# A change to a kernel

A Trainium2 kernel in Tile for eight cores. Each change is traced through the code before it is run; then its result is given, and at the end why.

## The inputs

From the reference program:

~~~python
kernel_name = 'mk_macaron_d1_jaxref_r8_542a7a'
_drawn_inputs = setup_float32
def setup_float32(seed: int=0):
    np.random.seed(seed)
    _w = jnp.asarray
    def _L0_attn_setup():
        import jax, jax.numpy as jnp
        import numpy as np
        B, L, D, H = (4, 128, 128, 16)
        HD = D // H
        MAX_LEN = 128
        SCALE = HD ** 0.5
        def _rel_idx(seq_len):
            r = jnp.arange(seq_len)
            dist = r[None, :] - r[:, None]
            return jnp.clip(dist, -MAX_LEN, MAX_LEN) + MAX_LEN
        key = jax.random.key(0)
        ks = jax.random.split(key, 7)
        sd = 1.0 / np.sqrt(D)
        x = jax.random.normal(ks[0], (B, L, D), dtype=jnp.float32)
        Wq = jax.random.normal(ks[1], (D, D), dtype=jnp.float32) * sd
        Wk = jax.random.normal(ks[2], (D, D), dtype=jnp.float32) * sd
        Wv = jax.random.normal(ks[3], (D, D), dtype=jnp.float32) * sd
        Wo = jax.random.normal(ks[4], (D, D), dtype=jnp.float32) * sd
        pek = jax.random.normal(ks[5], (2 * MAX_LEN + 1, HD), dtype=jnp.float32) / np.sqrt(HD)
        pev = jax.random.normal(ks[6], (2 * MAX_LEN + 1, HD), dtype=jnp.float32) / np.sqrt(HD)
        return {'x': x, 'Wq': Wq, 'Wk': Wk, 'Wv': Wv, 'Wo': Wo, 'pek': pek, 'pev': pev}
    _L0_attn_in = _L0_attn_setup()
    def _L0_ffn_setup():
        import jax, jax.numpy as jnp
        import numpy as np
        B, S, D = (4, 512, 128)
        DD = 4 * D
        N_EXPERTS = 8
        CAPACITY = 1.0
        LN_EPS = 1e-05
        key = jax.random.key(0)
        ks = jax.random.split(key, 8)
        s1 = 1.0 / np.sqrt(D)
        s2 = 1.0 / np.sqrt(DD)
        return {'x': jax.random.normal(ks[0], (B, S, D), jnp.float32), 'gate_w': jax.random.normal(ks[1], (N_EXPERTS, D), jnp.float32) * 0.02, 'ln_w': jnp.ones((D,), jnp.float32), 'ln_b': jnp.zeros((D,), jnp.float32), 'fc1s': jax.random.normal(ks[2], (N_EXPERTS, DD, D), jnp.float32) * s1, 'b1s': jax.random.normal(ks[3], (N_EXPERTS, DD), jnp.float32) * s1, 'fc2s': jax.random.normal(ks[4], (N_EXPERTS, D, DD), jnp.float32) * s2, 'b2s': jax.random.normal(ks[5], (N_EXPERTS, D), jnp.float32) * s2}
    _L0_ffn_in = _L0_ffn_setup()
    _d = {'L0_attn_x': _L0_attn_in['x'], 'L0_attn_Wq': _L0_attn_in['Wq'], 'L0_attn_Wk': _L0_attn_in['Wk'], 'L0_attn_Wv': _L0_attn_in['Wv'], 'L0_attn_Wo': _L0_attn_in['Wo'], 'L0_attn_pek': _L0_attn_in['pek'], 'L0_attn_pev': _L0_attn_in['pev'], 'L0_ffn_gate_w': _L0_ffn_in['gate_w'], 'L0_ffn_ln_w': _L0_ffn_in['ln_w'], 'L0_ffn_ln_b': _L0_ffn_in['ln_b'], 'L0_ffn_fc1s': _L0_ffn_in['fc1s'], 'L0_ffn_b1s': _L0_ffn_in['b1s'], 'L0_ffn_fc2s': _L0_ffn_in['fc2s'], 'L0_ffn_b2s': _L0_ffn_in['b2s']}
    _x0 = _d['L0_attn_x']
    _d['L0_attn_x'] = jax.random.normal(jax.random.fold_in(jax.random.key(0), 1), (16, 256, 128), dtype=_x0.dtype)
    del _x0
    return _d
def setup_float32(seed=0):
    import zlib
    import numpy as np
    out = dict(_drawn_inputs(seed))
    spreads = {'L0_ffn_ln_w': (1.0, 0.6), 'L0_ffn_ln_b': (0.0, 0.8)}
    factors = {'L0_ffn_b1s': 8.0, 'L0_ffn_b2s': 8.0}
    for name, (base, spread) in spreads.items():
        noise = np.random.default_rng([zlib.crc32(name.encode()), seed]).standard_normal(out[name].shape)
        drawn = base * np.exp(spread * noise) if base else spread * noise
        out[name] = jnp.asarray(drawn.astype(out[name].dtype))
    for name, factor in factors.items():
        out[name] = (out[name] * factor).astype(out[name].dtype)
    return out
def setup_inputs():
    return {k: jnp.asarray(v).astype(jnp.bfloat16) for k, v in setup_float32(0).items()}
~~~

## The kernel

This version passes the check below. Parts that the changes do not touch are left out, as marked.

~~~python
import numpy as np
import concourse.bass as bass
from concourse import mybir
F32 = mybir.dt.float32
F16 = mybir.dt.float16
BF = mybir.dt.bfloat16
ACT = mybir.ActivationFunctionType
ALU = mybir.AluOpType
AX = mybir.AxisListType
GROUPS = [list(range(8))]
EPS = 1e-5
ROUNDS = 6
WAYS = 17
STAGE = 3
# ... lines 15 to 23 left out
def bcast(ap, dim, n):
    return ap.unsqueeze(dim).broadcast_to(list(ap.shape[:dim]) + [n] + list(ap.shape[dim:]))
def setup(k):
    nc, tc, cst, stg, ps, ins = k.nc, k.tc, k.cst, k.stg, k.ps, k.ins
    k.x_sb = cst.tile([128, 4, 128], BF, name="x_sb")
    fc1n = stg.tile([128, 4, 128], BF, name="fc1n")
    fc2n = stg.tile([128, 512], BF, name="fc2n")
    gln = stg.tile([10, 128], BF, name="gln")
    b1n = stg.tile([8, 512], BF, name="b1n")
    b2n = stg.tile([8, 128], BF, name="b2n")
    wn = {n: stg.tile([128, 128], BF, name="n" + n) for n in ("Wq", "Wk", "Wv", "Wo")}
    ekn = stg.tile([128, 3, 2, 64], BF, name="ekn")
    pvn = stg.tile([128, 2048], BF, name="pvn")
# ... lines 37 to 44 left out
    for n in ("Wq", "Wk", "Wv", "Wo"):
        nc.sync.dma_start(out=wn[n][:], in_=ins["L0_attn_" + n][:, :])
    tab = nc.dram_tensor("pe_tab", [2, 391, 8], BF)
    for t, n in enumerate(("L0_attn_pek", "L0_attn_pev")):
# ... lines 49 to 51 left out
    k.idb = cst.tile([128, 128], BF, name="idb")
    nc.gpsimd.memset(k.idb[:], 0.0)
    nc.gpsimd.affine_select(k.idb[:], k.idb[:], pattern=[[-1, 128]], compare_op=ALU.not_equal, fill=1.0, base=0, channel_multiplier=1)
    k.idf = cst.tile([128, 128], F32, name="idf")
    nc.gpsimd.memset(k.idf[:], 0.0)
    nc.gpsimd.affine_select(k.idf[:], k.idf[:], pattern=[[-1, 128]], compare_op=ALU.not_equal, fill=1.0, base=0, channel_multiplier=1)
    k.blk = cst.tile([128, 128], F32, name="blk")
    nc.gpsimd.memset(k.blk[:], 1.0)
    bv = k.blk[:].rearrange("p (j s) -> p j s", s=8)
    nc.gpsimd.affine_select(bv, bv, pattern=[[-8, 16], [0, 8]], compare_op=ALU.is_ge, fill=0.0, base=0, channel_multiplier=1)
    nc.gpsimd.affine_select(bv, bv, pattern=[[8, 16], [0, 8]], compare_op=ALU.is_ge, fill=0.0, base=7, channel_multiplier=-1)
    hm = k.blk[:].rearrange("p (h s) -> p h s", s=8)[:, :, 0]
    k.hmr = stg.tile([128, 16], F32, name="hmr")
    nc.gpsimd.memset(k.hmr[:], 1.0)
    nc.gpsimd.affine_select(k.hmr[:], k.hmr[:], pattern=[[8, 16]], compare_op=ALU.is_ge, fill=0.0, base=-120, channel_multiplier=1)
    nc.gpsimd.affine_select(k.hmr[:], k.hmr[:], pattern=[[-8, 16]], compare_op=ALU.is_ge, fill=0.0, base=127, channel_multiplier=-1)
    jint = stg.tile([128, 1], mybir.dt.int32, name="jint")
    nc.gpsimd.iota(jint[:], pattern=[[0, 1]], base=8, channel_multiplier=1)
    k.mhalf = cst.tile([128, 8], F32, name="mhalf")
    nc.vector.memset(k.mhalf[:], -0.5)
    ones = stg.tile([128, 128], BF, name="ones")
    nc.vector.memset(ones[:], 1.0)
    k.ones1 = cst.tile([1, 128], F32, name="ones1")
    nc.vector.memset(k.ones1[:], 1.0)
# ... lines 76 to 89 stand in the diff
    gl = cst.tile([128, 10], F32, name="gl")
    k.gwB = cst.tile([128, 8], BF, name="gwB")
    k.gsum = cst.tile([128, 8], F32, name="gsum")
    k.gwT, k.lnT = gl[:, 0:8], gl[:, 8:10]
    def gate_consts():
        tg = ps.tile([128, 10], BF, name="tg", tag="sm")
        nc.tensor.transpose(tg[:], gln[:], k.idb[0:10, 0:10])
        nc.vector.tensor_copy(k.gwB[:], tg[:, 0:8])
        nc.vector.tensor_copy(gl[:], tg[:])
        gs = ps.tile([128, 8], F32, name="gs", tag="sm")
        nc.tensor.matmul(gs[:], lhsT=ones[:], rhs=k.gwB[:], start=True, stop=True)
        nc.vector.tensor_copy(k.gsum[:], gs[:])
    k.gate_consts = gate_consts
    def send1():
        cc, s1 = k.cc, k.sems.pop(0)
        i1 = cc.remote_dma_broadcast_einops(k.W1[:], w1[:], remote_sem=s1, repeat="R p f -> S p R f")
# ... lines 106 to 112 stand in the diff
        nc.scalar.copy(w2[:], t2[:].rearrange("p a f -> p (a f)"))
        cc, s2 = k.cc, k.sems.pop(0)
        i2 = cc.remote_dma_broadcast_einops(k.W2[:], w2[:], remote_sem=s2, repeat="R p f -> S p R f")
        cc.wait_inc(s2, i2, acquire=[k.W2[:]])
    k.send2 = send2
    def tables():
        k.sel = cst.tile([8, 128], F32, name="sel")
        nc.vector.tensor_copy(k.sel[:].rearrange("r (j s) -> r j s", s=8), bcast(k.idf[0:8, 0:8], 1, 16))
        k.b16 = cst.tile([128, 16], F16, name="b16")
        nc.vector.tensor_copy(k.b16[:], hm)
        nc.vector.tensor_scalar(jint[:], jint[:], 3, None, op0=ALU.logical_shift_right)
        jf = stg.tile([128, 1], F32, name="jf")
        nc.vector.tensor_copy(jf[:], jint[:])
        k.jst = cst.tile([128, ROUNDS], F32, name="jst")
        for r in range(ROUNDS):
            nc.vector.tensor_scalar(k.jst[:, r:r + 1], jf[:], float(WAYS) ** -(r + 1), None, op0=ALU.mult)
# ... lines 129 to 135 stand in the diff
        nc.vector.tensor_copy(k.b1T[:], tb1[:])
    k.biases = biases
    def tps(dst, src, rows, cols, tag="sm"):
        t = ps.tile([cols, rows], BF, name="tp", tag=tag)
        nc.tensor.transpose(t[:], src, k.idb[0:rows, 0:rows])
        nc.vector.tensor_copy(dst, t[:])
    def consts_a():
        im = stg.tile([32, 4], F32, name="im")
        nc.vector.tensor_reduce(im[:], k.idf[0:32, 0:32].rearrange("p (e i) -> p i e", i=4), axis=AX.X, op=ALU.max)
        b2p = ps.tile([32, 128], F32, name="b2p", tag="sm")
        rep = stg.tile([8, 32], BF, name="rep")
        nc.vector.tensor_copy(rep[:].rearrange("p (e i) -> p e i", i=4), bcast(k.idf[0:8, 0:8], 2, 4))
# ... lines 148 to 157 stand in the diff
        nc.vector.tensor_reduce(mr[:], k.hmr[:].rearrange("p (c m) -> p m c", m=8), axis=AX.X, op=ALU.max)
        k.mrev = cst.tile([128, 64], F32, name="mrev")
        nc.vector.tensor_copy(k.mrev[:].rearrange("p (q r) -> p q r", r=8), bcast(mr[:], 1, 8))
        k.bm = cst.tile([128, 2], F32, name="bm")
        nc.vector.tensor_reduce(k.bm[:], hm.rearrange("p (r b s) -> p b r s", b=2, s=2), axis=AX.XY, op=ALU.max)
        rbm = stg.tile([128, 8], F32, name="rbm")
        nc.vector.tensor_reduce(rbm[:], hm.rearrange("p (c s) -> p c s", s=2), axis=AX.X, op=ALU.max)
        hs = stg.tile([128, 16], F32, name="hs")
# ... lines 166 to 177 stand in the diff
            nc.sync.dma_start(out=ekn[:, :, c, :], in_=bass.AP(tensor=ta.tensor, offset=ta.offset, ap=[[8, 128], [1024, 3], [1, 64]]))
        nc.sync.dma_start(out=pvn[:], in_=bass.AP(tensor=ta.tensor, offset=ta.offset + 391 * 8 + 56, ap=[[8, 128], [1, 2048]]))
        k.PVS = cst.tile([128, 64, 33], BF, name="PVS")
# ... lines 181 to 191 stand in the diff
        t = ps.tile([128, 3, 128], BF, name="tek", tag="sm")
        for t_ in range(3):
# ... lines 194 to 212 stand in the diff
        k.nc.tensor.matmul(t[:], lhsT=k.idb[:], rhs=k.xT0[:].rearrange("p i t -> p (i t)"), start=True, stop=True, skip_group_check=True)
def stats(k, x, two):
    nc, wk = k.nc, k.wk
    st = wk.tile([128, 4, 6], F32, name="bst", tag="bst")
    mv = wk.tile([128, 4, 2], F32, name="bmv", tag="bmv")
    for i in range(4):
        nc.vector.bn_stats(st[:, i, :], x[:, i, :])
    for i in range(4):
        nc.vector.bn_aggr(mv[:, i, :], st[:, i, :])
    ve = wk.tile([128, 2, 4], F32, name="ve", tag="ve")
    nc.vector.tensor_scalar(ve[:, 0], mv[:, :, 1], EPS, None, op0=ALU.add)
    n = 1
    if two:
        nc.vector.scalar_tensor_tensor(ve[:, 1], ve[:, 0], EPS, mv[:, :, 1], op0=ALU.mult, op1=ALU.add)
        n = 2
    rs = wk.tile([128, 2, 4], F32, name="rs", tag="rs")
    for a in reversed(range(n)):
        nc.gpsimd.tensor_tensor(rs[:, a], ve[:, a], k.mhalf[:, 0:4], op=ALU.pow)
    return mv, rs
# ... lines 232 to 237 stand in the diff
    lg = ps.tile([128, 4, 8], F32, name="lg", tag="sm")
# ... lines 239 to 253 stand in the diff
        else:
# ... lines 255 to 268 stand in the diff
    sm = wk.tile([128, 4], F32, name="sm_", tag="sm_")
    nc.vector.tensor_reduce(sm[:], ex[:], axis=AX.X, op=ALU.add)
# ... lines 271 to 296 stand in the diff
    ljs = wk.tile([128, ROUNDS], F32, name="ljs", tag="ljs")
    w = wk.tile([128, 8, 4], F32, name="w", tag="w")
    wT = wk.tile([32, 128], BF, name="wT", tag="wT")
    def compare(r):
        jk = wk.tile([128, 512], BF, name="jk", tag="jk")
        nc.vector.tensor_scalar(jk[:], sr[:], th[:, r:r + 1], None, op0=ALU.is_ge, op1=ALU.add, accum_out=cn[:, r:r + 1])
        if r + 1 < ROUNDS:
            nc.vector.tensor_tensor(ljs[:, r:r + 1], lo[:, r:r + 1], k.jst[:, r + 1:r + 2], op=ALU.add)
    def spread():
        srp = ps.tile([128, 512], F32, name="srp", tag="sm")
        nc.tensor.matmul(srp[:], lhsT=k.sel[:], rhs=rcv[:], start=True, stop=True)
        nc.vector.tensor_copy(sr[:], srp[:])
        compare(0)
    def count(r):
        step = float(WAYS) ** -(r + 1)
        c = ps.tile([128, 16], F32, name="c", tag="sm")
        nc.tensor.matmul(c[:], lhsT=cn[:, r:r + 1].broadcast_to([128, 128]), rhs=k.b16[:], start=True, stop=True)
        ge = wk.tile([128, 16], F32, name="ge", tag="ge")
        nc.vector.tensor_scalar(ge[:], c[:], 511.5, None, op0=ALU.is_ge, op1=ALU.add, accum_out=n[:, r:r + 1])
        if r + 1 < ROUNDS:
            nc.vector.tensor_scalar(th[:, r + 1:r + 2], n[:, r:r + 1], step, ljs[:, r:r + 1], op0=ALU.mult, op1=ALU.add)
        nc.vector.tensor_scalar(lo[:, r + 1:r + 2], n[:, r:r + 1], step, lo[:, r:r + 1], op0=ALU.mult, op1=ALU.add)
        if r + 1 < ROUNDS:
            compare(r + 1)
        else:
            inc = cc.remote_dma_broadcast_einops(tr[:], lo[0:1, ROUNDS:ROUNDS + 1], remote_sem=st, repeat="R p c -> S p (R c)")
            cc.wait_inc(st, inc, acquire=[tr[:]])
    def weigh():
        tb = ps.tile([128, 8], F32, name="tb", tag="sm")
        nc.tensor.matmul(tb[:], lhsT=k.ones1[:], rhs=tr[:], start=True, stop=True)
        nc.vector.tensor_tensor(w[:], p[:], bcast(tb[:], 2, 4), op=ALU.is_ge)
        nc.vector.tensor_tensor(w[:], w[:], p[:], op=ALU.mult)
    def weigh_t():
        wTp = ps.tile([32, 128], F32, name="wTp", tag="sm")
        nc.tensor.transpose(wTp[:], w[:].rearrange("p e i -> p (e i)"), k.idf[:])
        nc.vector.tensor_copy(wT[:], wTp[:])
    oe = wk.tile([128, 8, 4, 128], BF, name="oe", tag="oe")
    os = wk.tile([128, 8, 4, 128], BF, name="os", tag="os")
    wb = [bcast(w[:, e, :], 2, 128) for e in range(8)]
    hs, hT, o = {}, {}, {}
    def up(u):
        e, f = u // 2, u % 2
        hs[u] = h = ps.tile([128, 2, 512], F32, name="h", tag="big")
        for j in range(2):
            a = 2 * f + j
            nc.tensor.matmul(h[:, j, :], lhsT=k.W1[:, e, 128 * a:128 * a + 128], rhs=yT[:], start=True, stop=True)
    def gelu(u):
        e, f = u // 2, u % 2
        if f == 0:
            hT[e] = wk.tile([128, 4, 512], BF, name="hT", tag="hT", bufs=3)
        for j in range(2):
            a = 2 * f + j
# ... lines 349 to 358 stand in the diff
                nc.tensor.matmul(o[e][:, i, :], lhsT=hT[e][:, a, i * 128:(i + 1) * 128], rhs=k.W2[:, e, 128 * a:128 * a + 128],
                                 start=(a == 0 and i == 0), stop=(a == 3), skip_group_check=True)
# ... lines 361 to 384 stand in the diff
        if u % 2 and e < 6:
            nc.vector.tensor_copy(oe[:, e], o[e])
        if u == 13:
            nc.vector.tensor_tensor(os[:, 6], o[6], wb[6], op=ALU.mult)
            for e in range(4):
                (nc.gpsimd if e < 2 else nc.vector).tensor_tensor(os[:, e], oe[:, e], wb[e], op=ALU.mult)
    for e in (4, 5):
        for i in range(4):
            nc.scalar.activation(os[:, e, i], oe[:, e, i], ACT.Copy, scale=w[:, e, i:i + 1])
    if first:
        nc.scalar.activation(k.warm[:], hT[7][0:1, 3, 0:1], ACT.Exp)
    acc = ps.tile([128, 512], F32, name="acc", tag="sm")
# ... lines 397 to 406 stand in the diff
def attention(k, x, x2T):
    nc, wk, ps = k.nc, k.wk, k.ps
    mv, rs = stats(k, x, False)
    x1p = ps.tile([128, 4, 128], F32, name="x1p", tag="sm")
# ... lines 411 to 417 stand in the diff
    xb = wk.tile([128, 4, 128], BF, name="xb", tag="yn")
    for i in range(4):
        if i % 2 == 0:
# ... lines 421 to 430 stand in the diff
    nc.scalar.copy(xTv[:, 1:4:2], tpx[:, 1:4:2])
    xh = xT[:].rearrange("d (b f q) -> d f b q", b=2, f=2)
    qp = ps.tile([128, 2, 256], F32, name="qp", tag="sm")
# ... lines 434 to 453 stand in the diff
        if eng == "v":
            nc.vector.tensor_scalar(QH[:, f, h], src, k.mcol[:, h:h + 1], None, op0=ALU.mult)
        else:
            nc.scalar.activation(QH[:, f, h], src, ACT.Copy, scale=k.mcol[:, h:h + 1])
# ... lines 458 to 473 stand in the diff
    for half in range(2):
        for kt in range(half + 1):
            P[half, kt] = wk.tile([128, 128, 32], BF, name="P%d%d" % (half, kt), tag="P", bufs=3)
    units = [(u, kt, t) for u in range(4) for kt in reversed(range(u // 2 + 1)) for t in range(2)]
    Ss = {}
    def scores(n):
        u, kt, t = units[n]
        q0 = 64 * u + 32 * t
        Ss[n] = S = ps.tile([128, 2, 512], F32, name="S", tag="big")
        Sc = S[:].rearrange("p c (q b h) -> p c b q h", b=2, h=8)
        for b in range(2):
            for c in range(2):
                nc.tensor.matmul(Sc[:, c, b], lhsT=KTv[64 * c:64 * c + 64, kt, b],
                                 rhs=QH[64 * c:64 * c + 64, u // 2, :, b, q0 % 128:q0 % 128 + 32].rearrange("p h q -> p q h"),
                                 start=(b == 0), stop=False, skip_group_check=True, tile_position=(64 * c, 0))
        for j in range(4):
            q = q0 + 8 * j
            w0 = 128 * kt - q + 255
            for c in range(2):
                nc.tensor.matmul(S[:, c, 128 * j:128 * j + 128], lhsT=k.EK[64 * c:64 * c + 64, w0:w0 + 128],
                                 rhs=QX[64 * c:64 * c + 64, q:q + 8].rearrange("p q b h -> p (q b h)"), start=False, stop=True,
                                 skip_group_check=True, tile_position=(64 * c, 0))
    def exps(n):
        u, kt, t = units[n]
        half = u // 2
        qh = 64 * (u % 2) + 32 * t
        Pt = P[half, kt][:, qh:qh + 32, :]
        nc.scalar.activation(Pt.rearrange("p q (b c h) -> p c (q b) h", b=2, c=2), Ss[n][:].rearrange("p c (x h) -> p c x h", h=8), ACT.Exp, scale=float(8.0 ** -0.5))
# ... lines 502 to 539 stand in the diff
            for r in range(4):
                for t in range(2):
                    nc.tensor.matmul(rc[:, b, :, r], lhsT=k.SelZ[:, 2 * r + b].rearrange("p h d -> p (h d)"), rhs=rh[:, t, 32 * half:32 * half + 32],
                                     start=(t == 0), stop=(t == 1), skip_group_check=True)
        rcs = wk.tile([128, 2, 128], F32, name="rcs", tag="rcs", bufs=2)
        (nc.vector.tensor_copy if half == 0 else nc.scalar.copy)(rcs[:], rc[:].rearrange("p b q r -> p b (q r)"))
        nc.vector.tensor_tensor(OT[:, :, 128 * half:128 * half + 128], O[half][:], rcs[:], op=ALU.mult)
# ... lines 547 to 553 stand in the diff
            nc.vector.tensor_copy(V4[:, :, :, h, 8 * h:8 * h + 8], vv[:, :, :, h, :])
    def heads1():
        nc.vector.tensor_copy(QT[:, 1], qp[:, 1])
        nc.vector.tensor_copy(KT[:, 1], kp[:, 1])
        for h in range(8):
            head(1, h, "v")
    after = {
# ... lines 561 to 570 stand in the diff
    for f in after[1]:
        f()
    for n in range(12):
        exps(n)
        if n + 2 < 12:
# ... lines 576 to 595 stand in the diff
        for i in range(2 * rp, 2 * rp + 2):
            nc.tensor.transpose(xo[:, i, :], x2T[:, i, :], k.idf[:])
    return xo
def kernel(tc, ins, outs):
    nc = tc.nc
    k = Ctx()
    k.nc, k.tc, k.ins = nc, tc, ins
    with (
        tc.tile_pool(name="cst", bufs=1) as cst,
        tc.tile_pool(name="stg", bufs=1) as stg,
        tc.tile_pool(name="wk", bufs=1) as wk,
        tc.tile_pool(name="ps", bufs=2, space=bass.MemoryType.PSUM) as ps,
    ):
        k.cst, k.stg, k.wk, k.ps = cst, stg, wk, ps
        k.W1 = cst.tile([128, 8, 512], BF, name="W1")
        k.W2 = cst.tile([128, 8, 512], BF, name="W2")
        k.rcv = [cst.tile([8, 512], F32, name="rcv%d" % t) for t in range(2)]
        k.tr = [cst.tile([1, 8], F32, name="tr%d" % t) for t in range(2)]
        every = [cst.tile([128, 8, 256], BF, name="every%d" % t) for t in range(2)]
        x1 = cst.tile([128, 4, 128], F32, name="x1")
        x2 = cst.tile([128, 4, 128], F32, name="x2")
        x2T = cst.tile([128, 4, 128], F32, name="x2T")
        x3 = cst.tile([128, 4, 128], BF, name="x3")
        k.QH = cst.tile([128, 4096], BF, name="QH")
        outsb = [k.W1[:], k.W2[:], every[0][:], every[1][:]] + [t[:] for t in k.rcv + k.tr]
# ... lines 621 to 628 stand in the diff
            setup(k)
# ... lines 630 to 636 stand in the diff
                nc.vector.tensor_copy(x3[:], (x1 if STAGE == 1 else x2)[:])
            sf = k.sems[-2:]
            for t in range(2):
                inc = cc.remote_dma_broadcast_einops(every[t][:], x3[:, 2 * t:2 * t + 2].rearrange("p t d -> p (t d)"), remote_sem=sf[t], repeat="R p f -> S p R f")
                cc.wait_inc(sf[t], inc, acquire=[every[t][:]])
        oa = outs[0][:, :, :]
        for t in range(2):
            of = bass.AP(tensor=oa.tensor, offset=oa.offset + 256 * t, ap=[[512, 128], [65536, 8], [1, 256]])
            for q in range(2):
                (nc.sync if q % 2 else nc.scalar).dma_start(out=of[:, 4 * q:4 * q + 4], in_=every[t][:, 4 * q:4 * q + 4])
~~~

## The check

Each version is built for the chip and then run in the instruction-level simulator with its race detector on. The run must end, and the outputs must be finite and agree with the reference within bounds. A version can fail by a data race, a semaphore race, a deadlock, NaN or inf, wrong values, a read of memory that it has not written, or a refusal by the build. The simulator fills memory that was never written with NaN and refuses most reads of bytes that still belong to an earlier tile. Tile gives a tile its slot at its first write; tiles of one tag take their slots in the order in which the code first writes them, while other ready work may be reordered; a deadlock over slots is found when the kernel is built.

## Change 1, to the kernel above

~~~diff
--- before.py
+++ after.py
@@ -76,14 +76,14 @@
     warm = stg.tile([1, 1], F32, name="warm")
     k.warm = warm
     nc.scalar.activation(warm[:], k.ones1[0:1, 0:1], ACT.Exp)
-    xTp = ps.tile([128, 4, 128], BF, name="xTp", tag="mid", bufs=1)
+    xTp = ps.tile([128, 4, 128], BF, name="xTp", tag="mid")
     for i in range(4):
         nc.tensor.transpose(xTp[:, i, :], k.x_sb[:, i, :], k.idb[:])
     k.xT0 = cst.tile([128, 4, 128], BF, name="xT0")
     nc.scalar.copy(k.xT0[:], xTp[:])
     w1 = stg.tile([128, 512], BF, name="w1")
     w2 = stg.tile([128, 512], BF, name="w2")
-    t1 = ps.tile([128, 4, 128], BF, name="t1", tag="mid", bufs=1)
+    t1 = ps.tile([128, 4, 128], BF, name="t1", tag="mid")
     for a in range(4):
         nc.tensor.transpose(t1[:, a, :], fc1n[:, a, :], k.idb[:])
     nc.scalar.copy(w1[:], t1[:].rearrange("p a f -> p (a f)"))
@@ -106,7 +106,7 @@
         cc.wait_inc(s1, i1, acquire=[k.W1[:]])
     k.send1 = send1
     def send2():
-        t2 = ps.tile([128, 4, 128], BF, name="t2", tag="mid", bufs=1)
+        t2 = ps.tile([128, 4, 128], BF, name="t2", tag="mid")
         f2 = fc2n[:].rearrange("d (p a) -> d a p", a=4)
         for a in range(4):
             nc.tensor.transpose(t2[:, a, :], f2[:, a, :], k.idb[:])
@@ -129,7 +129,7 @@
     k.tables = tables
     def biases():
         k.b1T = cst.tile([128, 4, 8], F32, name="b1T")
-        tb1 = ps.tile([128, 4, 8], BF, name="tb1", tag="mid", bufs=1)
+        tb1 = ps.tile([128, 4, 8], BF, name="tb1", tag="mid")
         b1v = b1n[:].rearrange("e (p a) -> e a p", a=4)
         for a in range(4):
             nc.tensor.transpose(tb1[:, a, :], b1v[:, a, :], k.idb[0:8, 0:8])
@@ -148,10 +148,16 @@
         nc.tensor.matmul(b2p[:], lhsT=rep[:], rhs=b2n[:], start=True, stop=True)
         k.b2x = cst.tile([32, 4, 128], BF, name="b2x")
         nc.vector.tensor_tensor(k.b2x[:], bcast(b2p[:], 1, 4), bcast(im[:], 2, 128), op=ALU.mult)
-        for n in ("Wq", "Wk", "Wv"):
-            t = cst.tile([128, 128], BF, name=n + "T")
-            setattr(k, n + "T", t)
-            tps(t[:], wn[n][:], 128, 128)
+    k.consts_a = consts_a
+    def qkvo():
+        k.WT = cst.tile([128, 4, 128], BF, name="WT")
+        t = ps.tile([128, 4, 128], BF, name="tw", tag="sm")
+        for j, n in enumerate(("Wq", "Wk", "Wv", "Wo")):
+            nc.tensor.transpose(t[:, j, :], wn[n][:], k.idb[:])
+        nc.scalar.copy(k.WT[:], t[:])
+        k.WqT, k.WkT, k.WvT, k.WoT = [k.WT[:, j, :] for j in range(4)]
+    k.qkvo = qkvo
+    def consts_m():
         k.mcol = cst.tile([128, 8], F32, name="mcol")
         nc.vector.tensor_reduce(k.mcol[:], hm.rearrange("p (c m) -> p m c", m=8), axis=AX.X, op=ALU.max)
         mr = stg.tile([128, 8], F32, name="mr")
@@ -166,12 +172,15 @@
         nc.vector.tensor_reduce(hs[:], k.idf[:].rearrange("p (c h) -> p h c", h=16), axis=AX.X, op=ALU.max)
         k.SelZ = cst.tile([128, 8, 16, 8], BF, name="SelZ")
         k.WqR = cst.tile([128, 16, 8, 8], BF, name="WqR")
-        nc.gpsimd.tensor_copy(k.WqR[:], bcast(k.WqT[:].rearrange("p (h d) -> p h d", d=8), 2, 8))
+        nc.gpsimd.tensor_copy(k.WqR[:], bcast(k.WqT.rearrange("p (h d) -> p h d", d=8), 2, 8))
         hsb = stg.tile([128, 16, 8], BF, name="hsb")
         nc.gpsimd.tensor_copy(hsb[:], bcast(hs[:], 2, 8))
+        k.hsb, k.rbm = hsb, rbm
+    k.consts_m = consts_m
+    def consts_z():
         for c in range(8):
-            nc.vector.tensor_scalar(k.SelZ[:, c], hsb[:], rbm[:, c:c + 1], None, op0=ALU.mult)
-    k.consts_a = consts_a
+            nc.vector.tensor_scalar(k.SelZ[:, c], k.hsb[:], k.rbm[:, c:c + 1], None, op0=ALU.mult)
+    k.consts_z = consts_z
     def consts_b(after):
         nc.vector.tensor_copy(pvn[0:1, 0:1], after)
         for c in range(2):
@@ -181,11 +190,11 @@
         nc.gpsimd.memset(k.PVS[:, :, 32:33], 1.0)
         k.V1 = cst.tile([128, 4, 16, 32], BF, name="V1")
         nc.gpsimd.memset(k.V1[:], 0.0)
+        k.wor = stg.tile([128, 8, 8, 16], BF, name="wor")
+        nc.gpsimd.tensor_copy(k.wor[:], bcast(wn["Wo"][:].rearrange("o (h d) -> o d h", d=8), 2, 8))
     k.consts_b = consts_b
     def consts_p():
         nc.gpsimd.tensor_copy(k.PVS[:, :, 0:32], pvn[:].rearrange("p (c m) -> p c m", m=32))
-        k.wor = stg.tile([128, 8, 8, 16], BF, name="wor")
-        nc.gpsimd.tensor_copy(k.wor[:], bcast(wn["Wo"][:].rearrange("o (h d) -> o d h", d=8), 2, 8))
     k.consts_p = consts_p
     def consts_c():
         k.EK = cst.tile([128, 384], BF, name="EK")
@@ -194,19 +203,14 @@
             nc.tensor.transpose(t[:, t_, :], ekn[:, t_].rearrange("p c d -> p (c d)"), k.idb[:])
         nc.vector.tensor_copy(k.EK[:], t[:].rearrange("p t c -> p (t c)"))
     k.consts_c = consts_c
-    def consts_d():
-        k.WoT = cst.tile([128, 128], BF, name="WoT")
-        t = ps.tile([128, 128], BF, name="two", tag="mid", bufs=1)
-        nc.tensor.transpose(t[:], wn["Wo"][:], k.idb[:])
-        nc.scalar.copy(k.WoT[:], t[:])
-        k.WoZ = cst.tile([128, 2, 8, 128], BF, name="WoZ")
-        for dq in range(2):
-            t = ps.tile([128, 4, 128], BF, name="tz", tag="mid", bufs=1)
-            for j in range(4):
-                nc.tensor.transpose(t[:, j, :], k.wor[:, 4 * dq + j].rearrange("o c h -> o (c h)"), k.idb[:])
-            for b in range(2):
-                nc.scalar.activation(k.WoZ[:, b, 4 * dq:4 * dq + 4, :], t[:], ACT.Copy, scale=k.bm[:, b:b + 1])
+    k.WoZ = cst.tile([128, 8, 128], BF, name="WoZ")
+    def consts_d(dq=0):
+        t = ps.tile([128, 4, 128], BF, name="tz", tag="sm")
+        for j in range(4):
+            nc.tensor.transpose(t[:, j, :], k.wor[:, 4 * dq + j].rearrange("o c h -> o (c h)"), k.idb[:])
+        nc.vector.tensor_copy(k.WoZ[:, 4 * dq:4 * dq + 4, :], t[:])
     k.consts_d = consts_d
+    k.consts_e = lambda: consts_d(1)
 def warm(k, n):
     t = k.ps.tile([128, 512], F32, name="warm", tag="big")
     for _ in range(n):
@@ -232,6 +236,8 @@
 def ffn(k, x, xs, xT, xout, first):
     nc, tc, wk, ps = k.nc, k.tc, k.wk, k.ps
     mv, rs = stats(k, xs, True)
+    if not first:
+        k.nc.scalar.copy(x[:], xs[:])
     if first:
         k.send1()
         k.gate_consts()
@@ -239,15 +245,21 @@
     for i in range(4):
         nc.tensor.matmul(lg[:, i, :], lhsT=xT[:, i, :], rhs=k.gwB[:] if first else k.gwT, start=True, stop=True)
     mg = wk.tile([128, 4, 8], F32, name="mg", tag="mg")
-    warm(k, 3)
+    warm(k, 3 if first else 6)
     nc.vector.tensor_tensor(mg[:], bcast(mv[:, :, 0], 2, 8), bcast(k.gsum[:], 1, 4), op=ALU.mult)
+    nc.vector.tensor_tensor(mg[:], lg[:], mg[:], op=ALU.subtract)
+    mx = wk.tile([128, 4], F32, name="mx", tag="mx")
+    nc.vector.tensor_reduce(mx[:], mg[:], axis=AX.X, op=ALU.max)
+    ex = wk.tile([128, 4, 8], F32, name="ex", tag="ex")
+    nc.vector.tensor_tensor(ex[:], mg[:], bcast(mx[:], 2, 8), op=ALU.subtract)
     if first:
+        k.biases()
         k.send2()
         k.tables()
     ab = wk.tile([128, 3, 4], F32, name="ab", tag="ab")
     nc.vector.scalar_tensor_tensor(ab[:, 2], mv[:, :, 0], -1.0, rs[:, 1], op0=ALU.mult, op1=ALU.mult)
     yn = wk.tile([128, 4, 128], BF, name="yn", tag="yn")
-    tpy = ps.tile([128, 512], BF, name="tpy", tag="mid", bufs=1)
+    tpy = ps.tile([128, 512], BF, name="tpy", tag="mid")
     for i in range(4):
         if i % 2 == 0:
             nc.vector.tensor_scalar(yn[:, i, :], x[:, i, :], mv[:, i, 0:1], rs[:, 1, i:i + 1], op0=ALU.subtract, op1=ALU.mult)
@@ -255,14 +267,10 @@
             nc.scalar.activation(yn[:, i, :], x[:, i, :], ACT.Identity, scale=rs[:, 1, i:i + 1], bias=ab[:, 2, i:i + 1])
     for i in (0, 2, 1, 3):
         nc.tensor.transpose(tpy[:, i * 128:(i + 1) * 128], yn[:, i, :], k.idb[:])
-    warm(k, 3)
-    nc.vector.tensor_tensor(mg[:], lg[:], mg[:], op=ALU.subtract)
-    mx = wk.tile([128, 4], F32, name="mx", tag="mx")
-    nc.vector.tensor_reduce(mx[:], mg[:], axis=AX.X, op=ALU.max)
-    ex = wk.tile([128, 4, 8], F32, name="ex", tag="ex")
-    nc.vector.tensor_tensor(ex[:], mg[:], bcast(mx[:], 2, 8), op=ALU.subtract)
     nc.vector.tensor_tensor(ex[:], ex[:], bcast(rs[:, 0], 2, 8), op=ALU.mult)
     nc.scalar.activation(ex[:], ex[:], ACT.Exp)
+    if first:
+        k.qkvo()
     nc.scalar.activation(k.warm[:], k.ones1[0:1, 0:1], ACT.Gelu_apprx_tanh)
     yT = wk.tile([128, 512], BF, name="yT", tag="yT")
     nc.vector.tensor_scalar(yT[:], tpy[:], k.lnT[:, 0:1], k.lnT[:, 1:2], op0=ALU.mult, op1=ALU.add)
@@ -271,26 +279,6 @@
     nc.vector.reciprocal(sm[:], sm[:])
     p = wk.tile([128, 8, 4], F32, name="p", tag="p")
     nc.vector.tensor_tensor(p[:], ex[:].rearrange("p i e -> p e i"), bcast(sm[:], 1, 8), op=ALU.mult)
-    pTp = ps.tile([32, 128], F32, name="pTp", tag="sm")
-    nc.tensor.transpose(pTp[:], p[:].rearrange("p e i -> p (e i)"), k.idf[:])
-    pT = wk.tile([32, 128], F32, name="pT", tag="pT")
-    nc.vector.tensor_copy(pT[:], pTp[:])
-    rcv, tr = k.rcv.pop(0), k.tr.pop(0)
-    cc, sa, st = k.cc, k.sems.pop(0), k.sems.pop(0)
-    inc = cc.remote_dma_broadcast_einops(rcv[:], pT[:], remote_sem=sa, rearrange="R (S a) t -> S R (a t)", sizes={"a": 4})
-    cc.wait_inc(sa, inc, acquire=[rcv[:]])
-    nc.vector.tensor_scalar(ab[:, 0], rs[:, 0], 0.5, 1.0, op0=ALU.mult, op1=ALU.add)
-    nc.vector.scalar_tensor_tensor(ab[:, 1], mv[:, :, 0], -0.5, rs[:, 0], op0=ALU.mult, op1=ALU.mult)
-    lo = wk.tile([128, ROUNDS + 1], F32, name="lo", tag="lo")
-    th = wk.tile([128, ROUNDS + 1], F32, name="th", tag="th")
-    nc.vector.memset(lo[:, 0:1], 0.0)
-    nc.vector.tensor_copy(th[:, 0:1], k.jst[:, 0:1])
-    base = wk.tile([128, 4, 128], F32, name="base", tag="base")
-    for i in range(4):
-        nc.gpsimd.tensor_scalar(base[:, i, :], x[:, i, :], ab[:, 0, i:i + 1], ab[:, 1, i:i + 1], op0=ALU.mult, op1=ALU.add)
-    if first:
-        k.biases()
-        k.consts_b(pT[0:1, 0:1])
     sr = wk.tile([128, 512], F32, name="sr", tag="sr")
     cn = wk.tile([128, ROUNDS], F16, name="cn", tag="cn")
     n = wk.tile([128, ROUNDS], F32, name="n", tag="n")
@@ -349,10 +337,8 @@
             nc.scalar.activation(hT[e][:, a, :], hs[u][:, j, :], ACT.Gelu_apprx_tanh, bias=k.b1T[:, a, e:e + 1])
     def down(u):
         e, f = u // 2, u % 2
-        if u == 0:
-            o["t"] = ps.tile([128, 2, 4, 128], F32, name="o", tag="mid", bufs=1)
         if f == 0:
-            o[e] = o["t"][:, e % 2]
+            o[e] = ps.tile([128, 4, 128], F32, name="o", tag="mid")[:]
         for j in range(2):
             a = 2 * f + j
             for i in range(4):
@@ -361,24 +347,40 @@
     acc = None
     at = k.slots[0 if first else 1]
     up(0)
+    pTp = ps.tile([32, 128], F32, name="pTp", tag="sm")
+    nc.tensor.transpose(pTp[:], p[:].rearrange("p e i -> p (e i)"), k.idf[:])
+    pT = wk.tile([32, 128], F32, name="pT", tag="pT")
+    nc.vector.tensor_copy(pT[:], pTp[:])
+    rcv, tr = k.rcv.pop(0), k.tr.pop(0)
+    cc, sa, st = k.cc, k.sems.pop(0), k.sems.pop(0)
+    inc = cc.remote_dma_broadcast_einops(rcv[:], pT[:], remote_sem=sa, rearrange="R (S a) t -> S R (a t)", sizes={"a": 4})
+    cc.wait_inc(sa, inc, acquire=[rcv[:]])
+    nc.vector.tensor_scalar(ab[:, 0], rs[:, 0], 0.5, 1.0, op0=ALU.mult, op1=ALU.add)
+    nc.vector.scalar_tensor_tensor(ab[:, 1], mv[:, :, 0], -0.5, rs[:, 0], op0=ALU.mult, op1=ALU.mult)
+    lo = wk.tile([128, ROUNDS + 1], F32, name="lo", tag="lo")
+    th = wk.tile([128, ROUNDS + 1], F32, name="th", tag="th")
+    nc.vector.memset(lo[:, 0:1], 0.0)
+    nc.vector.tensor_copy(th[:, 0:1], k.jst[:, 0:1])
+    base = wk.tile([128, 4, 128], F32, name="base", tag="base")
+    for i in range(4):
+        nc.gpsimd.tensor_scalar(base[:, i, :], x[:, i, :], ab[:, 0, i:i + 1], ab[:, 1, i:i + 1], op0=ALU.mult, op1=ALU.add)
+    if first:
+        k.consts_b(pT[0:1, 0:1])
     up(1)
-    spread()
     for u in range(16):
         gelu(u)
         if u + 2 < 16:
             up(u + 2)
         for ev in at.get(u, ()):
-            if ev == "w":
+            if ev == "s":
+                spread()
+            elif ev == "w":
                 weigh()
             elif ev == "t":
                 weigh_t()
-            elif ev == "a" and first:
-                k.consts_a()
-            elif ev == "p" and first:
-                k.consts_p()
-            elif ev == "c" and first:
-                k.consts_c()
-            elif isinstance(ev, int):
+            elif isinstance(ev, str):
+                getattr(k, "consts_" + ev)()
+            else:
                 count(ev)
         down(u)
         e = u // 2
@@ -397,10 +399,9 @@
     nc.tensor.matmul(acc[:], lhsT=wT[:], rhs=k.b2x[:].rearrange("p i d -> p (i d)"), start=True, stop=False, skip_group_check=True)
     for e in (6, 0, 2, 4, 3, 1, 5):
         nc.tensor.matmul(acc[:], lhsT=k.idb[:], rhs=os[:, e].rearrange("p i d -> p (i d)"), start=False, stop=False, skip_group_check=True)
-    nc.vector.tensor_tensor(os[:, 7], o[7], wb[7], op=ALU.mult)
-    nc.tensor.matmul(acc[:], lhsT=k.idb[:], rhs=os[:, 7].rearrange("p i d -> p (i d)"), start=False, stop=True, skip_group_check=True)
-    if first:
-        k.consts_d()
+    for t in range(2):
+        nc.vector.tensor_tensor(os[:, 7, 2 * t:2 * t + 2], o[7][:, 2 * t:2 * t + 2], wb[7][:, 2 * t:2 * t + 2], op=ALU.mult)
+        nc.tensor.matmul(acc[:, 256 * t:256 * t + 256], lhsT=k.idb[:], rhs=os[:, 7, 2 * t:2 * t + 2].rearrange("p i d -> p (i d)"), start=False, stop=True, skip_group_check=True)
     av = acc[:].rearrange("p (i d) -> p i d", i=4)
     for t in range(2):
         nc.vector.scalar_tensor_tensor(xout[:, 2 * t:2 * t + 2], av[:, 2 * t:2 * t + 2], 0.5, base[:, 2 * t:2 * t + 2], op0=ALU.mult, op1=ALU.add)
@@ -411,7 +412,6 @@
     for i in range(4):
         nc.tensor.transpose(x1p[:, i, :], x[:, i, :], k.idf[:])
     x1T = wk.tile([128, 4, 128], F32, name="x1T", tag="x1T")
-    nc.scalar.copy(x1T[:], x1p[:])
     warm(k, 6)
     nb = wk.tile([128, 4], F32, name="nb", tag="nb")
     nc.vector.scalar_tensor_tensor(nb[:], mv[:, :, 0], -1.0, rs[:, 0], op0=ALU.mult, op1=ALU.mult)
@@ -421,10 +421,10 @@
             nc.vector.tensor_scalar(xb[:, i, :], x[:, i, :], mv[:, i, 0:1], rs[:, 0, i:i + 1], op0=ALU.subtract, op1=ALU.mult)
         else:
             nc.scalar.activation(xb[:, i, :], x[:, i, :], ACT.Identity, scale=rs[:, 0, i:i + 1], bias=nb[:, i:i + 1])
+    nc.scalar.copy(x1T[:], x1p[:])
     tpx = ps.tile([128, 4, 128], BF, name="tpa", tag="sm")
     for i in (0, 2, 1, 3):
         nc.tensor.transpose(tpx[:, i, :], xb[:, i, :], k.idb[:])
-    warm(k, 3)
     xT = wk.tile([128, 512], BF, name="xT", tag="yT")
     xTv = xT[:].rearrange("d (c r) -> d r c", r=4)
     nc.vector.tensor_copy(xTv[:, 0:4:2], tpx[:, 0:4:2])
@@ -434,20 +434,24 @@
     QT = wk.tile([128, 2, 256], BF, name="QT", tag="QT")
     KT = wk.tile([128, 2, 256], BF, name="KT", tag="KT")
     for f in range(2):
-        nc.tensor.matmul(qp[:, f, :], lhsT=k.WqT[:], rhs=xh[:, f], start=True, stop=True)
+        nc.tensor.matmul(qp[:, f, :], lhsT=k.WqT, rhs=xh[:, f], start=True, stop=True)
     nc.scalar.copy(QT[:, 0], qp[:, 0])
     QX = wk.tile([128, 256, 2, 8], BF, name="QX", tag="QX")
     xu = xT[:].rearrange("d (b u q) -> d u q b", b=2, u=4)
     gq = {}
     def qx_mm(u):
-        gq[u] = ps.tile([128, 8, 64, 2], F32, name="gq", tag="big" if u == 0 else "mid", bufs=2 if u == 0 else 1)
+        if u == 0:
+            t = ps.tile([128, 8, 64, 2], F32, name="gq", tag="big")
+            gq[u] = [t[:, 0:4], t[:, 4:8]]
+        else:
+            gq[u] = [ps.tile([128, 4, 64, 2], F32, name="gq", tag="mid")[:] for _ in range(2)]
         for h in range(8):
             for c in range(2):
-                nc.tensor.matmul(gq[u][64 * c:64 * c + 64, h], lhsT=k.WqR[:, 8 * c + h].rearrange("p r d -> p (r d)"), rhs=xu[:, u],
+                nc.tensor.matmul(gq[u][h // 4][64 * c:64 * c + 64, h % 4], lhsT=k.WqR[:, 8 * c + h].rearrange("p r d -> p (r d)"), rhs=xu[:, u],
                                  start=True, stop=True, skip_group_check=True, tile_position=(0, 64 * c))
     def qx(u, hh):
         dst = QX[:, 64 * u:64 * u + 64, :, 4 * hh:4 * hh + 4].rearrange("p q b h -> p h q b")
-        nc.vector.tensor_tensor(dst, gq[u][:, 4 * hh:4 * hh + 4], bcast(bcast(k.mrev[:], 1, 4), 3, 2), op=ALU.mult)
+        nc.vector.tensor_tensor(dst, gq[u][hh], bcast(bcast(k.mrev[:], 1, 4), 3, 2), op=ALU.mult)
     QH = k.QH[:].rearrange("p (f h b q) -> p f h b q", f=2, h=8, b=2)
     def head(f, h, eng):
         src = QT[:, f].rearrange("p (b q) -> p b q", b=2)
@@ -458,16 +462,16 @@
     qx_mm(0)
     kp = ps.tile([128, 2, 256], F32, name="kp", tag="sm")
     for f in range(2):
-        nc.tensor.matmul(kp[:, f, :], lhsT=k.WkT[:], rhs=xh[:, f], start=True, stop=True)
+        nc.tensor.matmul(kp[:, f, :], lhsT=k.WkT, rhs=xh[:, f], start=True, stop=True)
     qx_mm(1)
     for h in range(4):
         head(0, h, "a")
     head(0, 4, "v")
     head(0, 5, "v")
+    head(0, 6, "v")
+    head(0, 7, "v")
     qx(0, 0)
     qx(0, 1)
-    head(0, 6, "v")
-    head(0, 7, "v")
     nc.scalar.copy(KT[:, 0], kp[:, 0])
     KTv = KT[:].rearrange("p f (b q) -> p f b q", b=2)
     P = {}
@@ -502,38 +506,45 @@
         if kt == half:
             nc.gpsimd.affine_select(Pt, Pt, pattern=[[1, 32], [0, 32]], compare_op=ALU.is_ge, fill=0.0, base=qh, channel_multiplier=-1)
     OT = wk.tile([128, 2, 256], BF, name="OT", tag="OT")
-    Rl = wk.tile([128, 8, 64], BF, name="Rl", tag="Rl")
+    Rl = wk.tile([128, 8, 2, 64], BF, name="Rl", tag="Rl")
+    rrm = wk.tile([128, 2, 64], F32, name="rrm", tag="rrm")
     rr = wk.tile([128, 64], F32, name="rr", tag="rr")
     rh = wk.tile([128, 2, 64], BF, name="rh", tag="rh")
     R, O, rcs = {}, {}, {}
-    def relv(u):
+    def relv(u, a, kts=None):
         half = u // 2
-        R[u] = ps.tile([128, 2, 512], F32, name="R", tag="mid", bufs=1)
-        for j in range(16):
-            q4 = 16 * u + j
+        kts = range(half + 1) if kts is None else kts
+        if kts[0] == 0 or half == 0 or (u, a) not in R:
+            if (u, a) not in R:
+                R[u, a] = ps.tile([128, 8, 33], F32, name="R", tag="mid")
+        for j in range(8):
+            q4 = 16 * u + 8 * a + j
             q1 = q4 % 32
-            for kt in range(half + 1):
-                nc.tensor.matmul(R[u][:, j // 8, 33 * (j % 8):33 * (j % 8) + 33], lhsT=P[half, kt][:, 4 * q1:4 * q1 + 4, :].rearrange("p r c -> p (r c)"),
-                                 rhs=k.PVS[:, 63 - q4 + 32 * kt, :], start=(kt == 0), stop=(kt == half), skip_group_check=True)
+            for kt in kts:
+                nc.tensor.matmul(R[u, a][:, j, :], lhsT=P[half, kt][:, 4 * q1:4 * q1 + 4, :].rearrange("p r c -> p (r c)"),
+                                 rhs=k.PVS[:, 63 - q4 + 32 * kt, :], start=(kt == half), stop=(kt == 0), skip_group_check=True)
     def relv_out(u):
-        Rv = R[u][:, :, 0:264].rearrange("p a (q m) -> p a q m", m=33)
         sl = slice(16 * u, 16 * u + 16)
-        rv = rr[:, sl].rearrange("p (a q) -> p a q", a=2)
-        nc.vector.reciprocal(rv, Rv[:, :, :, 32])
+        for a in range(2):
+            nc.vector.reciprocal(rr[:, 16 * u + 8 * a:16 * u + 8 * a + 8], R[u, a][:, :, 32])
         nc.vector.tensor_copy(rh[:, 0, sl], rr[:, sl])
         nc.vector.tensor_tensor(rh[:, 1, sl], rr[:, sl], rh[:, 0, sl], op=ALU.subtract)
-        for r in range(4):
-            pr = slice(32 * r, 32 * r + 32)
-            nc.vector.tensor_tensor(Rl[pr, :, sl].rearrange("p d (a q) -> p a q d", a=2), Rv[pr, :, :, 8 * (3 - r):8 * (3 - r) + 8],
-                                    bcast(rr[pr, sl].rearrange("p (a q) -> p a q", a=2), 3, 8), op=ALU.mult)
-    def content(half):
-        O[half] = ps.tile([128, 2, 128], F32, name="O", tag="sm")
-        for b in range(2):
-            for h in range(4):
-                for kt in range(half + 1):
+        nc.vector.tensor_tensor(rrm[:, :, sl], bcast(rr[:, sl], 1, 2), bcast(k.bm[:], 2, 16), op=ALU.mult)
+        for a in range(2):
+            s8 = slice(16 * u + 8 * a, 16 * u + 8 * a + 8)
+            for r in range(4):
+                pr = slice(32 * r, 32 * r + 32)
+                src = R[u, a][pr, :, 8 * (3 - r):8 * (3 - r) + 8].rearrange("p q m -> p m q")
+                nc.vector.tensor_tensor(Rl[pr, :, :, s8], bcast(src, 2, 2), bcast(rrm[pr, :, s8], 1, 8), op=ALU.mult)
+    def content(half, kts=None):
+        if half not in O:
+            O[half] = ps.tile([128, 2, 128], F32, name="O", tag="sm")
+        for kt in (range(half, -1, -1) if kts is None else kts):
+            for b in range(2):
+                for h in range(4):
                     for g in range(4):
                         nc.tensor.matmul(O[half][32 * g:32 * g + 32, b, :], lhsT=k.V1[:, 2 * b + kt, 4 * g + h, :], rhs=P[half, kt][:, :, 16 * b + 4 * g + h],
-                                         start=(h == 0 and kt == 0), stop=(h == 3 and kt == half), skip_group_check=True, tile_position=(0, 32 * g))
+                                         start=(h == 0 and kt == half), stop=(h == 3 and kt == 0), skip_group_check=True, tile_position=(0, 32 * g))
     def content_out(half):
         rc = ps.tile([128, 2, 32, 4], F32, name="rc", tag="sm")
         for b in range(2):
@@ -547,7 +558,7 @@
     def values():
         vp = ps.tile([128, 4, 128], F32, name="vp", tag="sm")
         for t in range(4):
-            nc.tensor.matmul(vp[:, t, :], lhsT=xT[:, 128 * t:128 * t + 128], rhs=k.WvT[:], start=True, stop=True)
+            nc.tensor.matmul(vp[:, t, :], lhsT=xT[:, 128 * t:128 * t + 128], rhs=k.WvT, start=True, stop=True)
         vv = vp[:].rearrange("p t (g h d) -> p t g h d", g=4, h=4)
         V4 = k.V1[:].rearrange("p t (g h) m -> p t g h m", h=4)
         for h in range(4):
@@ -561,10 +572,11 @@
         1: [lambda: qx(1, 0), lambda: qx(1, 1), lambda: qx_mm(2), heads1, lambda: qx(2, 0), lambda: qx(2, 1)],
         3: [values],
         4: [lambda: qx_mm(3), lambda: qx(3, 0), lambda: qx(3, 1)],
-        6: [lambda: relv(0), lambda: relv_out(0)],
-        7: [lambda: relv(1), lambda: relv_out(1)],
+        6: [lambda: relv(0, 0), lambda: relv(0, 1), lambda: relv_out(0)],
+        7: [lambda: relv(1, 0), lambda: relv(1, 1), lambda: relv_out(1)],
         8: [lambda: content(0), lambda: content_out(0)],
-        10: [lambda: relv(2), lambda: relv_out(2)],
+        10: [lambda: relv(2, 0), lambda: relv(2, 1), lambda: relv_out(2)],
+        11: [lambda: relv(3, 0, [1]), lambda: relv(3, 1, [1]), lambda: content(1, [1]), lambda: relv(3, 0, [0])],
     }
     scores(0)
     scores(1)
@@ -576,20 +588,19 @@
             scores(n + 2)
             for f in after.get(n + 2, ()):
                 f()
-    relv(3)
+    relv(3, 1, [0])
     relv_out(3)
-    content(1)
+    content(1, [0])
     content_out(1)
     OTv = OT[:].rearrange("p b (q r) -> p r b q", r=4)
     ys = [ps.tile([128, 2, 512], F32, name="y", tag="big") for _ in range(2)]
     yv = [ys[r // 2][:, r % 2, 0:128] for r in range(4)]
     for r in range(4):
-        nc.tensor.matmul(yv[r].rearrange("p (b q) -> p b q", b=2), lhsT=k.WoT[:], rhs=OTv[:, r], start=True, stop=False, skip_group_check=True)
+        nc.tensor.matmul(yv[r].rearrange("p (b q) -> p b q", b=2), lhsT=k.WoT, rhs=OTv[:, r], start=True, stop=False, skip_group_check=True)
     for d in range(8):
-        for b in range(2):
-            for r in range(4):
-                nc.tensor.matmul(yv[r][:, 64 * b:64 * b + 64], lhsT=k.WoZ[32 * r:32 * r + 32, b, d, :], rhs=Rl[32 * r:32 * r + 32, d, :],
-                                 start=False, stop=(d == 7), skip_group_check=True, tile_position=(32 * r, 0))
+        for r in range(4):
+            nc.tensor.matmul(yv[r], lhsT=k.WoZ[32 * r:32 * r + 32, d, :], rhs=Rl[32 * r:32 * r + 32, d].rearrange("p b q -> p (b q)"),
+                             start=False, stop=(d == 7), skip_group_check=True, tile_position=(32 * r, 0))
     xo = ps.tile([128, 4, 128], F32, name="xo", tag="sm")
     for rp in range(2):
         nc.vector.tensor_tensor(x2T[:, 2 * rp:2 * rp + 2, :], ys[rp][:, :, 0:128], x1T[:, 2 * rp:2 * rp + 2, :], op=ALU.add)
@@ -621,8 +632,8 @@
         ET = mybir.EngineType
         four = {ET.Pool, ET.PE, ET.DVE, ET.Activation}
         k.slots = [
-            {1: ["a"], 3: [0], 5: [1], 6: [2, "p"], 8: [3, "c"], 9: [4], 11: [5], 13: ["w", "t"]},
-            {2: [0], 4: [1], 5: [2], 7: [3], 9: [4], 10: [5], 12: ["w", "t"]},
+            {0: ["s"], 1: ["d"], 2: ["m", "e"], 3: [0], 4: [1], 5: ["p"], 6: [2], 7: [3, "c"], 8: ["z"], 9: [4], 10: [5], 11: ["a"], 12: ["w", "t"]},
+            {0: ["s"], 3: [0], 4: [1], 6: [2], 7: [3], 9: [4], 10: [5], 12: ["w", "t"]},
         ]
         with tc.collective(replica_groups=GROUPS, shared_outs=outsb, sems=8) as cc, tc.manual_schedule(engines=four):
             k.cc, k.sems = cc, list(cc.sems)
@@ -630,7 +641,8 @@
             ffn(k, k.x_sb, k.x_sb, k.xT0, x1, True)
             if STAGE >= 2:
                 xo = attention(k, x1, x2T)
-                nc.scalar.copy(x2[:], xo[:])
+                if STAGE == 2:
+                    nc.scalar.copy(x2[:], xo[:])
             if STAGE >= 3:
                 ffn(k, x2, xo, x2T, x3, False)
             else:
~~~

### Trace

1. Hunks, in order.
- `setup`: `xTp`, `t1`, `t2`, `tb1` lose `bufs=1`, so tag `mid` takes the pool's 2.
- `consts_a` is split into `consts_a`, `qkvo`, `consts_m`, `consts_z`. The weights share `WT`, transposed through `tw` (tag `sm`).
- `wor` moves to `consts_b`. `consts_d` is cut by `dq`, `WoZ` becomes [128, 8, 128], and `consts_e` is new.
- `ffn`: an added copy `x <- xs`, earlier `mg`/`mx`/`ex`, the all-to-all of `p` after `up(0)`, `o[e]` as one tile per expert, dispatch by string, and the last expert in two halves.
- `attention`: `gq` split into two `mid` tiles, `relv` and `content` split by `kt` with new `start` terms, `rrm` added, `Rl` given a `b` dimension, new `after[11]`, shorter tail.
- `kernel`: new slots, and `x2` copied only at STAGE 2.

2. PSUM space. `big` holds [128, 2, 512] F32 = 4096 bytes, 2 banks, times 2 = 4. `sm` is at most 2048 bytes, times 2 = 2 banks. `mid` now holds `o` [128, 4, 128] F32 = 2048, `gq` 4*64*2*4 = 2048, `R` 8*33*4 = 1056 and `tpy` 1024, so 1 bank times 2. The total is 8 of 8 banks, which fits.

3. Dispatch. `getattr(k, "consts_" + ev)()` sees d, m, e, p, c, z, a in the first list. `k.consts_d`, `consts_m`, `consts_p`, `consts_c`, `consts_z`, `consts_a` are set, and `k.consts_e = lambda: consts_d(1)`. The strings "s", "w", "t" are caught before, and integers reach `count(ev)`. Every name exists.

4. Are the constants written before use? `qkvo` runs in the first `ffn` before the expert loop. `consts_m` at slot 2 reads `k.WqT` from it and sets `hsb`, `rbm`, which `consts_z` reads at slot 8. `consts_d` at slot 1 reads `wor`, which `consts_b` writes between `up(0)` and `up(1)`. `mrev`, `bm`, `mcol` come from `consts_m`. `b2x` comes from "a" at slot 11, before the `acc` matmul. This place is clean.

5. Slots of `mid` in `ffn`. `o[0]` and `o[1]` take two slots; `o[2]` needs `oe[:, 0]` copied from `o[0]`, issued at u = 1, before `down(4)`. `o[6]` is read at u = 13, and `o[7]` takes the other slot at u = 14. In attention, `gq[1]` takes both slots, `qx(1, 0)` and `qx(1, 1)` come before `qx_mm(2)`, and each `relv_out` precedes the next pair of R tiles. No cycle appears.

6. The added `scalar.copy(x[:], xs[:])` in the second `ffn` writes `x2` from `xo` ahead of the `yn` and `base` reads, and `os[:, 7]` halves read `o[7]` before each acc half. `mg` subtracts with only `lg` in PSUM. `rrm` is SBUF against `R` in PSUM, on matching partitions `pr`. Operands are legal.

7. `content` and the written-bits. For half 1, `content(1, [1])` runs b = 0, h = 0..3, then b = 1, h = 0 with `start=(h == 0 and kt == half)` true. `O` is [128, 2, 128] F32, 1024 bytes, so both b lie in one bank. The Trainium skill's PSUM page states that a first matmul clears the bits of the whole 2 KiB bank on the quadrants written. So the b = 1 start clears b = 0's bits in quadrant g. `content(1, [0])` then issues b = 0, h = 0 with start false onto clear bits and overwrites. The kt = 1 part of b = 0 is lost; finite, wrong.

8. `relv(2, a)`: `kts = range(2)`, so kt = 0 comes first, with `start=(kt == half)` false, then kt = 1 with start true. The second overwrites the first in the same 33 columns, so kt = 0 is lost for u = 2. For `relv(3, a, [1])`, j = 0..7 each start and clear the bank; only columns 231 to 263 keep their bits, and the later kt = 0 pass overwrites j = 0..6. Could the denominators be zero? Column 32 of `PVS` is 1.0, and the diagonal block keeps the key equal to the query, so `relv_out(2)` stays finite. These are wrong values.

9. When does `after[11]` run, and is its `P` written? `units`: u = 0 gives 0, 1; u = 1 gives 2, 3; u = 2 gives 4, 5 (kt 1) and 6, 7 (kt 0); u = 3 gives 8, 9 (kt 1) and 10, 11 (kt 0).
The loop is `exps(n)`, `if n + 2 < 12`, `scores(n + 2)`, then `after.get(n + 2, ())`. First trips: n = 0 fires key 2, n = 1 fires key 3. Middle: n = 4 fires key 6 after `exps(4)`, and `relv(0, a)` needs units 0, 1, which are done. n = 8 fires key 10, and `relv(2, a)` needs 4..7, done. n = 9 fires key 11, after `exps(9)` and before `exps(10)`.

10. In key 11, `relv(3, 0, [1])`, `relv(3, 1, [1])` and `content(1, [1])` read `P[1, 1]`, filled by units 4, 5, 8, 9: good. The fourth entry is `relv(3, 0, [0])`. There q4 = 48..55, q1 = 16..23, and lhsT is `P[half, kt][:, 4 * q1:4 * q1 + 4, :]`, so columns 64..95 of `P[1, 0]`.
Who writes these? `Pt = P[half, kt][:, qh:qh + 32, :]` with qh = 64*(u % 2) + 32*t. Units 6 and 7 (u = 2) write 0..63. Columns 64..95 belong to unit 10 (u = 3, kt = 0, t = 0), written by `exps(10)` at n = 10, one trip later.

11. Could another order rescue it? In code order the matmul read precedes the only write of those bytes, so the dependence is the write waiting for the read, not the reverse. The tag `P` has `bufs=3` and attention makes three tiles, P00, P10, P11, so no earlier tile of that tag filled them. `attention` is called once. The TensorE read of never-written SBUF happens on every schedule. The bytes hold NaN, which would pass through `R[3, 0]` into `Rl` and the output if the read were let through.

12. The tail `relv(3, 1, [0])` and `content(1, [0])` come after `exps(11)` and read written columns. `WoZ` without `bm` matches `rrm`, which masks b in `Rl`.

13. Weighing. The `start` faults of steps 7 and 8 give wrong finite values, visible only at the final comparison. The read of `P[1, 0]` columns 64..95 before `exps(10)` is certain and is met during the run, ahead of any comparison. Forecast: the version is expected to fail first as a read of memory never written, with NaN as the alternative face of the same fault.

Verdict before the run: it reads memory that it has not written, or goes out of bounds (chance of passing: 2 in 100).

### Result

The version read memory that it had not written, or went out of bounds.

~~~text
concourse.bass_interp.WorkerFailure: Worker process crashed during simulation: 1 (exit code 1), 2 (exit code 1), 3 (exit code 1), 4 (exit code 1), 5 (exit code 1), 6 (exit code 1), 7 (exit code 1), 8 (exit code 1)
Worker 1 raised RuntimeError: Attempt to read data for sbuf tensor P10_808 (id: 125) accessed memory that's uninitialized
(The other workers' errors are in this exception's `raised`, and on stderr.)
~~~

## Trying a fix

Step 10 found it: `P10_808` is `P[1, 0]`, whose columns 64..95 `relv(3, 0, [0])` reads before `exps(10)`. The call must follow that write; the tail supplies this. Steps 7 and 8 hold too: `start` may clear each bank once only, and `kt == half` must come first.

~~~diff
--- before.py
+++ after.py
@@ -514,5 +514,5 @@
     def relv(u, a, kts=None):
         half = u // 2
-        kts = range(half + 1) if kts is None else kts
+        kts = range(half, -1, -1) if kts is None else kts
         if kts[0] == 0 or half == 0 or (u, a) not in R:
             if (u, a) not in R:
@@ -523,5 +523,5 @@
             for kt in kts:
                 nc.tensor.matmul(R[u, a][:, j, :], lhsT=P[half, kt][:, 4 * q1:4 * q1 + 4, :].rearrange("p r c -> p (r c)"),
-                                 rhs=k.PVS[:, 63 - q4 + 32 * kt, :], start=(kt == half), stop=(kt == 0), skip_group_check=True)
+                                 rhs=k.PVS[:, 63 - q4 + 32 * kt, :], start=(j == 0 and kt == half), stop=(kt == 0), skip_group_check=True)
     def relv_out(u):
         sl = slice(16 * u, 16 * u + 16)
@@ -545,5 +545,5 @@
                     for g in range(4):
                         nc.tensor.matmul(O[half][32 * g:32 * g + 32, b, :], lhsT=k.V1[:, 2 * b + kt, 4 * g + h, :], rhs=P[half, kt][:, :, 16 * b + 4 * g + h],
-                                         start=(h == 0 and kt == half), stop=(h == 3 and kt == 0), skip_group_check=True, tile_position=(0, 32 * g))
+                                         start=(b == 0 and h == 0 and kt == half), stop=(h == 3 and kt == 0), skip_group_check=True, tile_position=(0, 32 * g))
     def content_out(half):
         rc = ps.tile([128, 2, 32, 4], F32, name="rc", tag="sm")
@@ -577,5 +577,5 @@
         8: [lambda: content(0), lambda: content_out(0)],
         10: [lambda: relv(2, 0), lambda: relv(2, 1), lambda: relv_out(2)],
-        11: [lambda: relv(3, 0, [1]), lambda: relv(3, 1, [1]), lambda: content(1, [1]), lambda: relv(3, 0, [0])],
+        11: [lambda: relv(3, 0, [1]), lambda: relv(3, 1, [1]), lambda: content(1, [1])],
     }
     scores(0)
@@ -589,4 +589,5 @@
             for f in after.get(n + 2, ()):
                 f()
+    relv(3, 0, [0])
     relv(3, 1, [0])
     relv_out(3)
~~~

Every read of `P[1, 0]` now follows its writer. One `start` per bank, or per quadrant in `content`, leaves the other columns' bits clear, so their first matmul overwrites and the `kt = 0` pass adds. Tile counts and slot order stay, with 8 banks. The risk is a wrong value or race in the second `ffn`, which the stopped run never checked; its traced order looks sound, so a pass is likely. Chance of passing: 84 in 100.

The patched version passed the check.

The pass confirms that reading columns 64..95 of `P[1, 0]` only after `exps(11)` cures the read, and that the outputs agree; the patched version was not run on a chip. No run tested the three `start` and order hunks apart from the move, so none of them is proven alone. The patch gives up the place of `relv(3, 0, [0])` inside the loop; a call right after `exps(10)` would also follow its writer, ahead of `exps(11)` in code order.

## Why change 1 failed

The deciding rule is the check's own, confirmed by the message: unwritten bytes may not be read by a plain matmul such as this one. A read placed before its producer in program order makes the write wait for the read, so no schedule turns the order round. The original called `relv(3)` after the loop, so every `exps` came first. A chip would be harmed too: by the code, the matmul takes stale SBUF bytes and is not repeated.

The trace in hindsight. The forecast of the trace was right. Step 10 decided it, and step 11 closed off an earlier writer. The failing run settles which fault is reported first. The faults of steps 7 and 8 are not shown by it, since it stopped before its outputs were compared; the patched version mends them together with the read, and its pass does not separate them. In the original each sum finished its kt terms before the next start in its bank and quadrants. The try's rule that `start` may clear each bank once only is stricter than needed: `relv(2, a)` is not split, so with kt == half first one `start` per `j` would still be right there. The finding about `P[1, 0]` did not rest on left-out lines.

To carry over. When an accumulation is split and part of it is hoisted into a software-pipelined loop, compute the columns that the hoisted piece reads and the trip that writes them. Also recheck that no later `start` falls in the same bank and quadrants while a split sum is still open.
